# A change to a kernel

A Trainium2 kernel in raw Bass. Each change is traced through the code before it is run; then its result is given, and at the end why.

## The inputs

The reference program's inputs, by name, type and shape:

~~~text
x: float32 [8, 512, 32, 32]
L0_conv_gn_w: float32 [512]
L0_conv_gn_b: float32 [512]
L0_conv_qkv_w: float32 [1536, 512]
L0_conv_qkv_b: float32 [1536]
L0_conv_proj_w: float32 [512, 512]
L0_conv_proj_b: float32 [512]
L1_conv_w_qkv: float32 [1536, 512]
L1_conv_w_dw: float32 [1536, 1, 5, 5]
L1_conv_w_pw: float32 [192, 8, 8]
L1_conv_w_proj: float32 [512, 1024]
L1_conv_bn_gamma: float32 [512]
L1_conv_bn_beta: float32 [512]
~~~

## The kernel

This version passes the check below. Parts that the changes do not touch are left out, as marked.

~~~python
import numpy as np
import concourse.bass as bass
from concourse import mybir
from contextlib import ExitStack
FP32 = mybir.dt.float32
BF16 = mybir.dt.bfloat16
FP16 = mybir.dt.float16
ALU = mybir.AluOpType
ACT = mybir.ActivationFunctionType
AX = mybir.AxisListType
P = 128
B, C, SIDE = 8, 512, 32
N = SIDE * SIDE
HALF = 512
CT = C // P
NB = N // P
# ... lines 17 to 25 left out
BAND = 68
TABLE = 32 * 5 * BAND
# ... lines 28 to 30 left out
VK = P + HPT
class Chain:
    def __init__(self, eng, sem, base, per):
        self.eng, self.sem, self.base, self.per, self.n = eng, sem, base, per, 0
# ... lines 35 to 41 left out
WIDE = N + 2
def norm_and_qkv(nc, io, keep):
    UNITS = 12
    SLOTS = 3
    STAGES = 4
    with ExitStack() as ctx:
        sb = lambda name, shape, dt=FP32: ctx.enter_context(nc.sbuf_tensor(name, shape, dt))
        sem = lambda name: ctx.enter_context(nc.semaphore(name))
# ... lines 50 to 71 left out
        ps = [ctx.enter_context(nc.psum_tensor(f"ps_qkv{i}", [P, 2, HALF], FP32)) for i in range(SLOTS)]
# ... lines 73 to 106 left out
        with nc.Block() as block:
            @block.sync
            def _(sp):
# ... lines 110 to 120 left out
                def body(b, par, nxt, after):
                    for u in range(UNITS):
                        if u < 8:
                            sp.wait_ge(qk_evac, 8 * b + u + 1)
                            dst = io["qk_scr"][bass.ds(b, 1), u].rearrange("a p n -> p (a n)")
                        else:
                            sp.wait_ge(v_evac, 4 * b + u - 8 + 1 + 4)
                            j = 2 * (u - 8)
                            dst = io["v_scr"][bass.ds(b, 1), :, j:j + 2, :].rearrange("a p j n -> p (a j n)")
# ... lines 130 to 140 left out
            def _(pe):
# ... lines 142 to 147 left out
                def body(b, par, nxt, after):
                    pe.wait_ge(h_ready, CT * (b + 1))
                    for u in range(UNITS):
# ... lines 151 to 158 left out
                        slot = ps[u % SLOTS]
# ... lines 160 to 176 left out
            def _(act):
# ... lines 178 to 180 left out
                def normalise(b, par):
                    act.wait_ge(gn_affine, b + 1)
                    if not isinstance(b, int) or b >= 2:
                        act.wait_ge(unit_ready, UNITS * (b - 1))
                    for t in range(CT):
                        if not (isinstance(b, int) and b == 0 and t < 2):
                            act.wait_ge(h_ready, CT * b + t - 1)
                        for dst in (h32[t % 2][:], hh[par][:, t, :]):
                            last = nc.scalar.activation(dst, xs[par][:, t, :], ACT.Identity,
                                                        bias=shift[par][:, t:t + 1], scale=scale[par][:, t:t + 1])
                        last.then_inc(h_made, 1)
                def upper(c):
                    part = slice(c * C, (c + 1) * C)
                    act.wait_ge(w_in[c], 16)
                    nc.scalar.activation(w[:, :, part], w[:, :, part], ACT.Copy, scale=W_SCALE).then_inc(w_high, 1)
                    act.wait_ge(w_high, 2 * c + 1)
                    nc.scalar.activation(wh[:, :, part], w[:, :, part], ACT.Copy).then_inc(w_high, 1)
# ... lines 198 to 216 left out
            def _(dve):
# ... lines 218 to 247 left out
                def affine(b, par, ch):
# ... lines 249 to 256 left out
                    nc.vector.tensor_tensor(shift[par][:], gn_b[:], sq[:], ALU.subtract).then_inc(gn_affine, 1)
                def lower(c):
                    part = slice(c * C, (c + 1) * C)
                    dve.wait_ge(w_high, 2 * c + 2)
                    nc.vector.tensor_tensor(wl[:, :, part], w[:, :, part], wh[:, :, part], ALU.subtract).then_inc(w_split, 1)
# ... lines 262 to 270 left out
                def body(b, par, nxt, after):
# ... lines 272 to 274 left out
                    for u in range(UNITS):
                        st = stage[u % STAGES]
# ... lines 277 to 288 left out
                        nc.vector.tensor_reduce(keep["high"][:, u // 4, bass.ds(col, 1)], st[:], AX.X, ALU.max)
# ... lines 290 to 299 left out
            def _(pool):
# ... lines 301 to 304 left out
                def split(b, par):
                    for t in range(CT):
                        pool.wait_ge(h_made, CT * b + t + 1)
                        nc.gpsimd.tensor_tensor(hl[par][:, t, :], h32[t % 2][:], hh[par][:, t, :],
                                                ALU.subtract).then_inc(h_ready, 1)
                def fill_table():
                    pool.wait_ge(dw_in, 16)
                    pool.wait_ge(table_cleared, 1)
                    for g in range(4):
                        rows = slice(32 * g, 32 * (g + 1))
# ... lines 315 to 336 left out
def quant_params(nc, io, keep):
    with ExitStack() as ctx:
        sb = lambda name, shape, dt=FP32: ctx.enter_context(nc.sbuf_tensor(name, shape, dt))
# ... lines 340 to 347 left out
        with nc.Block() as block:
            @block.gpsimd
            def _(pool):
                pool.wait_ge(asked, 1)
                nc.gpsimd.partition_all_reduce(allx[:], own[:], P, bass.bass_isa.ReduceOp.max).then_inc(reduced, 1)
            @block.vector
            def _(dve):
# ... lines 355 to 358 left out
                link(nc.vector.tensor_reduce(own[:, 0:3], keep["high"][:], AX.X, ALU.max))
# ... lines 360 to 367 left out
                link(nc.vector.tensor_scalar(zp[:], zp[:], MAGIC, None, ALU.subtract))
# ... lines 369 to 372 left out
def attention0(nc, io, keep):
    MROWS = 3
    KA = D0 + MROWS
    VA = D0 + 1
# ... lines 377 to 382 stand in the diff
        w = sb("w_proj0", [P, CT, C])
        pbias = sb("proj0_bias", [P, CT])
        magic = sb("magic", [P, 2])
# ... lines 386 to 392 stand in the diff
        ex = [sb(f"exp{j}", [P, N]) for j in range(NB)]
        ex_lo = [sb(f"exp_lo{j}", [P, N], BF16) for j in range(NB)]
        part = [sb(f"max_parts{i}", [P, NB, 2]) for i in range(2)]
        rests = [sb(f"max_rests{i}", [P, NB, MROWS]) for i in range(2)]
        pieces = [t[:].bitcast(BF16)[:, :, 1::2] for t in rests]
        rden = sb("rden", [P, NB])
        oT = sb("o_t", [P, NB, P])
        oc = [sb(f"o_c{i}", [P, CT, N]) for i in range(2)]
        xr = sb("x_res", [P, CT, N])
        ys = [sb(f"y_stage{i}", [P, HALF]) for i in range(2)]
        xh = [sb(f"x1_high_stage{i}", [P, HALF], FP16) for i in range(2)]
        xl = [sb(f"x1_low_stage{i}", [P, HALF], FP16) for i in range(2)]
        ps_s = [ctx.enter_context(nc.psum_tensor(f"ps_s{i}", [P, HALF], FP32)) for i in range(2)]
        ps_x = [ctx.enter_context(nc.psum_tensor(f"ps_x{i}", [P, 2, HALF], FP32)) for i in range(2)]
        ps_o = ctx.enter_context(nc.psum_tensor("ps_o", [P, 2, HALF], FP32))
        sums = ps_o[:, :, 0:NB // 2 * VA].rearrange("p a (i c) -> p a i c", c=VA)
# ... lines 409 to 415 stand in the diff
        q_round = sem("c_q_round")
        q_int = sem("c_q_int")
# ... lines 418 to 424 left out
        x_evac = sem("c_x_evac")
        lo_made = sem("c_lo_made")
        rows_cleared = [sem(f"c_rows_cleared{i}") for i in range(4)]
# ... lines 428 to 433 stand in the diff
        def after(h, j, first, last):
            seq = []
            if j == 1 and h % 2 == 1 and not (first and h == 1):
                seq.append(("turn", (h - 3) // 2 % 4))
            if j == 3 and h > 0 and not first:
                seq.append(("proj", h - 1))
            if j == 5 and h == 7 and not first:
                seq.append(("proj", 7))
            if j == 6 and not (last and h == 7):
                seq.append(("rows", h))
            return seq
        def order(first, last):
            seq = []
# ... lines 447 to 472 stand in the diff
                nh, u = (h + 1, k) if k < 2 * NB else (h + 2, k - 2 * NB)
# ... lines 474 to 479 stand in the diff
            return t[:].bitcast(BF16)[:, 2 * i * P + 1:2 * (i + 1) * P:2]
        with nc.Block() as block:
            @block.gpsimd
            def _(pool):
# ... lines 484 to 490 stand in the diff
                    last = nc.gpsimd.memset(qa[i][:], 0.0)
                    if i % 2 == 1:
# ... lines 493 to 496 left out
                def remainder(b, h, j, n):
                    pool.wait_ge(x_evac, n)
                    nc.gpsimd.tensor_tensor(ex_lo[j][:], ex[j][:], ex[j][:].bitcast(BF16)[:, 1::2], ALU.subtract).then_inc(lo_made, 1)
                def max_pieces(b, h):
                    pc, up = rests[h % 2], pieces[h % 2]
                    pool.wait_ge(max_ready, 8 * b + h + 1)
                    nc.gpsimd.tensor_tensor(pc[:, :, 1], pc[:, :, 0], up[:, :, 0], ALU.subtract).then_inc(rest_made, 1)
                    pool.wait_ge(rest_made, 8 * b + h + 1)
                    nc.gpsimd.tensor_tensor(pc[:, :, 2], pc[:, :, 1], up[:, :, 1], ALU.subtract).then_inc(split_max, 1)
                max_pieces(0, 0)
                def body(b, par, first, last):
# ... lines 508 to 514 stand in the diff
            @block.sync
            def _(sp):
                for i in range(2):
# ... lines 518 to 527 stand in the diff
                    sp.dma_start(vf[:], io["v_scr"][bass.ds(b, 1)].rearrange("a p j n -> p (a j) n")).then_inc(v_in, 16)
                def load_x(b):
# ... lines 530 to 540 stand in the diff
                load_x(0)
                def body(b, par, first, last):
# ... lines 543 to 558 stand in the diff
                for i in range(2):
                    sp.wait_ge(out_st[i], 48 * (B - 1) * 4 + 48)
                sp.dma_start(keep["w_qkv1"][:], io["w_qkv1"][:, 0:P].rearrange("(t p) o -> p t o", p=P)).then_inc(keep["first_in"], 16)
# ... lines 562 to 568 stand in the diff
            def _(pe):
                def scores(b, h, u):
                    i, half = u // 2, u % 2
                    n = 128 * b + 16 * h + u
                    if u == 0:
                        pe.wait_ge(q_int, 16 * b + 4 * (h // 2) + 2 * (h % 2) + 2)
                        if not (isinstance(b, int) and b == 0 and h < 4):
                            pe.wait_ge(rows_cleared[(h + 1) % 4], 16 * (2 * b + (h - 3) // 4 + (1 if (h + 1) % 4 else 0)))
                    if not (isinstance(n, int) and n < 2):
                        pe.wait_ge(s_max, n - 1)
# ... lines 579 to 597 stand in the diff
                    last.then_inc(x_ready, 1)
                def weigh(b, par, h, j, n_exp):
                    pe.wait_ge(x_evac, n_exp)
                    pe.wait_ge(lo_made, 8 * (8 * b + h) + j + 1)
                    if j == 0:
                        if not (isinstance(b, int) and b == 0 and h == 0):
                            pe.wait_ge(o_norm, 8 * b + h)
                        if h == 0:
                            pe.wait_ge(v_round, VPARTS * (b + 1))
                    for i in range(NB):
                        for lo in range(2):
                            lhsT = ex_lo[j][:, i * P:(i + 1) * P] if lo else upper(ex[j], i)
                            last = nc.tensor.matmul(sums[:, i // 4, i % 4, :], lhsT, va[par][:, j, h, :],
# ... lines 611 to 627 stand in the diff
                        last = nc.tensor.matmul(slot[:, 0, :], w[:, t, ct * P:(ct + 1) * P], oc[par][:, t, cols],
                                                start=(t == 0), stop=(t == CT - 1))
                    last.then_inc(x_ready, 1)
                pe.wait_ge(prep, 2)
# ... lines 632 to 684 stand in the diff
                                         ACT.Identity, bias=magic[e * D0:(e + 1) * D0, 1:2]).then_inc(q_int, 1)
                def evac_rows(h, n, slot):
                    act.wait_ge(x_ready, n + 1)
                    nc.scalar.activation(qa[h % 4][D0:D0 + MROWS, :], flat(slot[D0:D0 + MROWS]),
                                         ACT.Copy).then_inc(x_evac, 1)
                def evac_turn(hp, par, n, slot):
# ... lines 691 to 713 stand in the diff
                            key = ("st", h, j)
                            if j == 0 and not (first and h == 0) and not (last and h > 4):
                                clear_rows(h)
                            act.wait_ge(x_ready, xnum(b, key, first) + 1)
                            if not (first and h == 0):
# ... lines 719 to 750 stand in the diff
                                            ALU.max, ALU.min).then_inc(q_round, 1)
                def quantise_v(b, par, stage, i, used):
                    rows = slice(2 * i, 2 * i + 2)
                    flat_v = vf[:, rows, :].rearrange("p j n -> p (j n)")
                    if stage == 0:
                        dve.wait_ge(v_in, 16 * (b + 1))
                        ch.done(nc.vector.tensor_scalar(flat_v, flat_v, keep["qinv"][:, 2:3], MAGIC, ALU.mult, ALU.add))
                    elif stage == 1:
# ... lines 759 to 761 left out
                    else:
# ... lines 763 to 765 left out
                        nc.vector.tensor_scalar(va[par][:, rows, :, 0:D0], vf[:, rows, :].rearrange("p j (h c) -> p j h c", c=D0),
                                                MAGIC, None, ALU.subtract).then_inc(v_round, 1)
# ... lines 768 to 770 left out
                                            ALU.max).then_inc(s_max, 1)
# ... lines 772 to 788 stand in the diff
                    ch.wait()
                    if n_turn is not None:
                        dve.wait_ge(x_ready, n_turn)
                    for a in range(2):
                        part_r = rden[:, 4 * a:4 * a + 4].unsqueeze(2).broadcast_to([P, NB // 2, D0])
                        last = nc.vector.tensor_tensor(oT[:, 4 * a:4 * a + 4, (h % 2) * D0:(h % 2 + 1) * D0], sums[:, a, :, 0:D0],
                                                       part_r, ALU.mult)
                    last.then_inc(o_norm, 1)
# ... lines 797 to 803 stand in the diff
                dve.wait_ge(prep, 3)
                for stage in range(3):
                    for i in range(VPARTS):
                        quantise_v(0, 0, stage, i, None)
# ... lines 808 to 817 stand in the diff
                    nonlocal ch
# ... lines 819 to 822 left out
                    for h in range(HEADS0):
# ... lines 824 to 850 stand in the diff
                        ch.close()
# ... lines 852 to 859 stand in the diff
    K, V, Q = range(3)
    RING = 3
    CHUNKS = 8
    TBUF = 3
    with ExitStack() as ctx:
        sb = lambda name, shape, dt=FP32: ctx.enter_context(nc.sbuf_tensor(name, shape, dt))
        sem = lambda name: ctx.enter_context(nc.semaphore(name))
        w32 = keep["w_qkv1"]
        wh = [sb(f"w_qkv1_high{i}", [P, CT, P], FP16) for i in range(2)]
        wl = [sb(f"w_qkv1_low{i}", [P, CT, P], FP16) for i in range(2)]
# ... lines 870 to 872 left out
        xh, xl = [[t[:, i] for t in keep["x_pair"]] for i in range(2)]
        raw = [sb(f"qkv1_{i}", [P, N]) for i in range(2)]
        img = keep["rows"][:].rearrange("p (c b y) -> p c b y", c=SIDE, y=PAD)
# ... lines 876 to 890 left out
        ps_x = [ctx.enter_context(nc.psum_tensor(f"ps1_x{i}", [P, 2, HALF], FP32)) for i in range(RING)]
        ps_y = ctx.enter_context(nc.psum_tensor("ps1_y", [P, HALF], FP32))
# ... lines 893 to 907 left out
        high_made = sem("d_high_made")
# ... lines 909 to 916 left out
        def step(u, b):
            j, kind = u // 3, u % 3
            seq = [("qkv", u, b)] if u < UN and b < B else []
# ... lines 920 to 946 left out
        for key in stages():
# ... lines 948 to 960 left out
        slot = lambda key: ps_x[ring[key] % RING]
# ... lines 962 to 967 left out
        with nc.Block() as block:
            @block.gpsimd
            def _(pool):
# ... lines 971 to 980 left out
                def store_k(half, j, b):
                    n = 16 * j + 8 * half + b
                    pool.wait_ge(act_evac, act_no[("point", 3 * j, b) if half else ("turn", 3 * j, b)] + 1)
# ... lines 984 to 1009 left out
            def _(sp):
# ... lines 1011 to 1013 left out
                def load_x1(u, b):
# ... lines 1015 to 1017 left out
                    sp.dma_start(xh[m % 2], io["x1_high"][b]).then_inc(x1_in[m % 2], 16)
                    sp.dma_start(xl[m % 2], io["x1_low"][b]).then_inc(x1_in[m % 2], 16)
# ... lines 1020 to 1026 left out
                def load_taps(m):
# ... lines 1028 to 1030 left out
                    for g in range(4):
                        src = bass.AP(io["tap_table"].tensor, (m // CHUNKS * 4 + g) * TABLE + c * 10 * BAND,
                                      [[1, 32], [TABLE // 2, 2], [1, 10 * BAND]])
                        sp.dma_start(tap[m % TBUF][32 * g:32 * (g + 1)], src).then_inc(tap_in[m % TBUF], 16)
                sp.dma_start(ident[:], io["ident"]).then_inc(ident_in, 16)
                load_x1(0, 1)
                for u in range(UN):
                    if u + 1 < UN:
                        load_w(u + 1)
                    for b in range(B):
# ... lines 1041 to 1043 left out
                        if u == 0 and b == 2:
                            sp.dma_start(mask[:], io["head_mask"]).then_inc(consts_in, 16)
                            for q in range(8):
                                h, l, g = q // 4, q // 2 % 2, q % 2
                                dst = slice(32 * (2 * h + l) + 16 * g, 32 * (2 * h + l) + 16 * g + 16)
                                src = slice(32 * (2 * g + l) + 16 * h, 32 * (2 * g + l) + 16 * h + 16)
                                sp.dma_start(pwc[dst], io["w_pw"][src]).then_inc(consts_in, 16)
# ... lines 1051 to 1057 left out
                    if u == UN - 1:
                        sp.wait_ge(x_ready, ring["qkv", u, B - 1] + 1)
                        src = io["w_proj1"].rearrange("(a t p) o -> a p t o", p=P, a=2)
# ... lines 1061 to 1076 left out
            def _(pe):
# ... lines 1078 to 1102 left out
                def turn(u, b):
                    key = ("turn", u, b)
                    free_slot(key)
                    if u == 0 and b == 0:
                        pe.wait_ge(ident_in, 16)
                    pe.wait_ge(act_evac, act_no["qkv", u, b] + 1)
                    for i in range(NB):
                        last = nc.tensor.transpose(slot(key)[:, i // 4, (i % 4) * P:(i % 4 + 1) * P],
                                                   raw[b % 2][:, i * P:(i + 1) * P], ident[:])
                    last.then_inc(x_ready, 1)
# ... lines 1113 to 1132 left out
                def point(u, b):
# ... lines 1134 to 1138 left out
                    src = cv[b % 2]
# ... lines 1140 to 1158 left out
                def outputs(half, j, b):
# ... lines 1160 to 1165 left out
                    for i in range(NB):
                        dst = slot(key)[:, i // 3, (i % 3) * VK:(i % 3 + 1) * VK] if i < 6 else ps_y[:, (i - 6) * VK:(i - 5) * VK]
# ... lines 1168 to 1229 left out
                def high(half, j, b):
                    key = ("back", half, j, b)
                    n = back_no[key]
                    act.wait_ge(x_ready, ring[key] + 1)
                    if n >= 2:
                        act.wait_ge(a_stored[n % 2], 32 * (n // 2))
                    nc.scalar.activation(ah[n % 2][:], flat(slot(key)[:]), ACT.Copy).then_inc(high_made, 1)
# ... lines 1237 to 1368 left out
def project_and_normalise(nc, io, keep):
# ... lines 1370 to 1373 left out
    CP = CT // 2
    with ExitStack() as ctx:
        sb = lambda name, shape, dt=FP32: ctx.enter_context(nc.sbuf_tensor(name, shape, dt))
        sem = lambda name: ctx.enter_context(nc.semaphore(name))
# ... lines 1378 to 1389 left out
        ps = [ctx.enter_context(nc.psum_tensor(f"ps_y{i}", [P, HALF], FP32)) for i in range(BANKS)]
# ... lines 1391 to 1396 left out
        y_made = sem("e_y_made")
# ... lines 1398 to 1443 left out
                def normalise(p, b):
                    act.wait_ge(affine_ready, p + 1)
                    for c in range(CP):
                        ct = CP * p + c
                        nc.scalar.activation(y[p][:, b, c, :], y[p][:, b, c, :], ACT.Identity,
                                             bias=shift[:, ct:ct + 1], scale=scale[:, ct:ct + 1]).then_inc(scaled, 1)
# ... lines 1450 to 1510 left out
                def store(p, b):
                    pool.wait_ge(added, CP * (B * p + b + 1))
                    dst = io["out"][b].rearrange("(t p) n -> p t n", p=P)[:, CP * p:CP * (p + 1), :]
                    pool.dma_start(dst, y[p][:, b]).then_inc(stored[b % 2], 16)
# ... lines 1515 to 1541 left out
        keep = {}
        sb = lambda name, shape: ctx.enter_context(nc.sbuf_tensor(name, shape, FP32))
# ... lines 1544 to 1565 left out
        keep["rows"] = sb("rows_of_x", [P, SIDE * B * PAD])
# ... lines 1567 to 1569 left out
    rows = keep["rows"][:, 0:8 * N].bitcast(FP16).rearrange("p (a t n) -> p a t n", a=4, n=HALF)
# ... lines 1571 to 1575 left out
def kernel(x, L0_conv_gn_w, L0_conv_gn_b, L0_conv_qkv_w, L0_conv_qkv_b, L0_conv_proj_w, L0_conv_proj_b,
# ... lines 1577 to 1607 left out
    feeds, io = {}, {}
# ... lines 1609 to 1611 left out
        io[name] = (nc.dram_tensor("in_" + name, a.shape, mybir.dt.from_np(a.dtype), kind="ExternalInput").ap())
    io["qk_scr"] = nc.dram_tensor("qk_scr", (B, 8, P, N), FP32, kind="Internal").ap()
    io["v_scr"] = nc.dram_tensor("v_scr", (B, P, NB, C), FP32, kind="Internal").ap()
    io["x1_scr"] = nc.dram_tensor("x1_scr", (B, P, CT, N), FP32, kind="Internal").ap()
    io["x1_high"] = nc.dram_tensor("x1_high", (B, P, CT, N), FP16, kind="Internal").ap()
    io["x1_low"] = nc.dram_tensor("x1_low", (B, P, CT, N), FP16, kind="Internal").ap()
# ... lines 1618 to 1622 left out
~~~

## The check

Each version is built for the chip and then run in the instruction-level simulator with its race detector on. The run must end, and the outputs must be finite and agree with the reference within bounds. A version can fail by a data race, a semaphore race, a deadlock, NaN or inf, wrong values, a read of memory that it has not written, or a refusal by the build. The simulator fills memory that was never written with NaN and refuses most reads of bytes that still belong to an earlier tile.

## Change 1, to the kernel above

~~~diff
--- before.py
+++ after.py
@@ -377,6 +377,7 @@
     LAG = 4
     AHEAD = 8
     VPARTS = 4
+    INTS = (3, 5)
     with ExitStack() as ctx:
         sb = lambda name, shape, dt=FP32: ctx.enter_context(nc.sbuf_tensor(name, shape, dt))
         sem = lambda name: ctx.enter_context(nc.semaphore(name))
@@ -386,7 +387,9 @@
         zero_rows = sb("zero_rows", [P, N], BF16)
         ident = sb("ident", [P, P])
         identb = sb("identb", [P, P], BF16)
-        qf, kf, vf = keep["q_pair"], keep["k_pair"], keep["v_in"]
+        qf = [keep["q_pair"], sb("q_pair1", [P, WIDE])]
+        kf = [keep["k_pair"], sb("k_pair1", [P, WIDE])]
+        vf = keep["v_in"]
         qa = [sb(f"q_int{i}", [P, N], BF16) for i in range(4)]
         ka = [sb(f"k_int{i}", [P, N], BF16) for i in range(4)]
         va = [sb(f"v_int{i}", [P, NB, HEADS0, VA], BF16) for i in range(2)]
@@ -409,7 +412,7 @@
         ident_in = sem("c_ident_in")
         proj_in = sem("c_proj_in")
         ident_cast = sem("c_ident_cast")
-        q_in, v_in = keep["q_in"], keep["v_read"]
+        q_in, v_in = [keep["q_in"], sem("c_q_in1")], keep["v_read"]
         xr_in = sem("c_xr_in")
         prep = sem("c_prep")
         q_scaled = sem("c_q_scaled")
@@ -428,6 +431,7 @@
         av_done = sem("c_av_done")
         o_norm = sem("c_o_norm")
         y_made = sem("c_y_made")
+        high_made = sem("c_high_made")
         res_done = sem("c_res_done")
         out_st = [sem(f"c_out{i}") for i in range(2)]
         chain = sem("c_chain")
@@ -447,26 +451,35 @@
             for h in range(HEADS0):
                 for j in range(NB):
                     seq += [("st", h, j)] + after(h, j, first, last)
-            return {k: i for i, k in enumerate(seq)}
-        at_first, at_mid, at_last = order(True, False), order(False, False), order(False, True)
-        XPER = len(at_mid)
-        MISSING = XPER - len(at_first)
+            return seq
+        seq_first, seq_mid, seq_last = order(True, False), order(False, False), order(False, True)
+        by_act = lambda seq: [k for k in seq if k[0] != "proj"]
+        XPER, EPER = len(seq_mid), len(by_act(seq_mid))
+        XMISS, EMISS = XPER - len(seq_first), EPER - len(by_act(seq_first))
         assert XPER % 2 == 0
+        def keys(b, first=False):
+            return seq_first if first else seq_last if isinstance(b, int) and b == B - 1 else seq_mid
         def xpos(b, key, first=False):
-            if first:
-                return 1 + at_first[key]
-            return 1 - MISSING + (at_last if isinstance(b, int) and b == B - 1 else at_mid)[key]
+            return (1 if first else 1 - XMISS) + keys(b, first).index(key)
         def xnum(b, key, first=False):
             return xpos(b, key, True) if first else b * XPER + xpos(b, key)
+        def emptied(b, key, first=False):
+            n = by_act(keys(b, first)).index(key) + 1
+            return 1 + n if first else b * EPER + 1 - EMISS + n
         def xslot(b, key, first):
             return ps_x[xpos(b, key, first) % 2]
-        TAIL = 1 - MISSING + (B - 1) * XPER + len(at_last)
+        TAIL = 1 - XMISS + (B - 1) * XPER + len(seq_last)
+        TAIL_EMPTIED = 1 - EMISS + (B - 1) * EPER + len(by_act(seq_last))
         def samples(eng, body):
             body(0, 0, True, False)
             with eng.Fori(0, (B - 2) // 2) as i:
                 body(2 * i + 1, 1, False, False)
                 body(2 * i + 2, 0, False, False)
             body(B - 1, (B - 1) % 2, False, True)
+        def lows(h, j, first):
+            if first or h == 0:
+                return []
+            return [h - 1] if j == 6 else [7] if j == 7 and h == 7 else []
         def halves(b, h, j, last):
             out = []
             for k in (2 * j + AHEAD, 2 * j + AHEAD + 1):
@@ -474,6 +487,7 @@
                 if not (last and nh >= HEADS0):
                     out.append((b, nh, u) if nh < HEADS0 else (b + 1, nh - HEADS0, u))
             return out
+        tail = [(t[:, 0:HALF], t[:, HALF:3 * HALF // 2].bitcast(FP16), t[:, 3 * HALF // 2:N].bitcast(FP16)) for t in ex]
         def flat(t):
             return t.rearrange("p a n -> p (a n)")
         def upper(t, i):
@@ -484,7 +498,7 @@
                 nc.gpsimd.memset(magic[:, 0:1], MAGIC)
                 nc.gpsimd.memset(magic[:, 1:2], -MAGIC)
                 nc.gpsimd.memset(zero_rows[:], 0.0)
-                for buf in (qf, kf):
+                for buf in qf + kf:
                     nc.gpsimd.memset(buf[:, N:WIDE], 0.0)
                 for i in range(4):
                     nc.gpsimd.memset(ka[i][:], 1.0)
@@ -508,7 +522,7 @@
                     for h in range(HEADS0):
                         nb_, nh = (b, h + 1) if h < 7 else (b + 1, 0)
                         for j in range(NB):
-                            remainder(b, h, j, xnum(b, ("st", h, j), first) + 1)
+                            remainder(b, h, j, emptied(b, ("st", h, j), first))
                             if j == 3 and not (last and h == 7):
                                 max_pieces(nb_, nh)
                 samples(pool, body)
@@ -518,10 +532,11 @@
                     sp.sem_inc(out_st[i], 48)
                 sp.dma_start(ident[:], io["ident"]).then_inc(ident_in, 16)
                 def load_pair(b, hp, g):
-                    if not (isinstance(g, int) and g == 0):
-                        sp.wait_ge(q_int, 4 * g)
-                    sp.dma_start(qf[:, 0:N], io["qk_scr"][bass.ds(b, 1), hp].rearrange("a p n -> p (a n)")).then_inc(q_in, 16)
-                    sp.dma_start(kf[:, 0:N], io["qk_scr"][bass.ds(b, 1), 4 + hp].rearrange("a p n -> p (a n)")).then_inc(q_in, 16)
+                    i = hp % 2
+                    if not (isinstance(g, int) and g < 2):
+                        sp.wait_ge(q_int, 4 * (g - 1))
+                    sp.dma_start(qf[i][:, 0:N], io["qk_scr"][bass.ds(b, 1), hp].rearrange("a p n -> p (a n)")).then_inc(q_in[i], 16)
+                    sp.dma_start(kf[i][:, 0:N], io["qk_scr"][bass.ds(b, 1), 4 + hp].rearrange("a p n -> p (a n)")).then_inc(q_in[i], 16)
                 def load_v(b):
                     if not (isinstance(b, int) and b == 0):
                         sp.wait_ge(v_round, VPARTS * b)
@@ -530,11 +545,11 @@
                     if not (isinstance(b, int) and b == 0):
                         sp.wait_ge(res_done, 8 * b)
                     sp.dma_start(xr[:], io["x"][bass.ds(b, 1)].rearrange("a (t p) n -> p (a t) n", p=P)).then_inc(xr_in, 16)
-                def store(b, m):
+                def store(b, m, staged=None):
                     sp.wait_ge(res_done, 8 * b + m + 1)
-                    for name, src in (("x1_scr", ys), ("x1_high", xh), ("x1_low", xl)):
+                    for name, src in zip(("x1_scr", "x1_high", "x1_low"), staged or (ys[m % 2][:], xh[m % 2][:], xl[m % 2][:])):
                         dst = io[name][bass.ds(b, 1), :, m // 2, (m % 2) * HALF:(m % 2 + 1) * HALF]
-                        sp.dma_start(dst.rearrange("a p n -> p (a n)"), src[m % 2][:]).then_inc(out_st[m % 2], 16)
+                        sp.dma_start(dst.rearrange("a p n -> p (a n)"), src).then_inc(out_st[m % 2], 16)
                 load_pair(0, 1, 1)
                 sp.dma_start(pbias[:], io["proj0_bias"]).then_inc(proj_in, 16)
                 sp.dma_start(w[:], io["w_proj0"].rearrange("(t p) o -> p t o", p=P)).then_inc(proj_in, 16)
@@ -543,16 +558,15 @@
                     if not last:
                         load_v(b + 1)
                     load_pair(b, 2, 4 * b + 2)
+                    load_pair(b, 3, 4 * b + 3)
                     stores = (lambda ms: None) if first else (lambda ms: [store(b - 1, m) for m in ms])
                     stores([0])
-                    load_pair(b, 3, 4 * b + 3)
+                    if not last:
+                        load_pair(b + 1, 0, 4 * b + 4)
                     stores([1, 2])
                     if not last:
-                        load_pair(b + 1, 0, 4 * b + 4)
-                    stores([3, 4])
-                    if not last:
                         load_pair(b + 1, 1, 4 * b + 5)
-                    stores([5, 6, 7])
+                    stores([3, 4, 5, 6, 7])
                     if not first:
                         load_x(b)
                 samples(sp, body)
@@ -562,7 +576,7 @@
                 sp.dma_start(keep["x_pair"][0][:, 0], io["x1_high"][0]).then_inc(keep["first_in"], 16)
                 sp.dma_start(keep["x_pair"][0][:, 1], io["x1_low"][0]).then_inc(keep["first_in"], 16)
                 for m in range(8):
-                    store(B - 1, m)
+                    store(B - 1, m, tail[m])
                 for i in range(2):
                     sp.wait_ge(out_st[i], 48 * B * 4 + 48)
             @block.tensor
@@ -579,19 +593,26 @@
                     nc.tensor.matmul(ps_s[half][:], qa[h % 4][:, i * P:(i + 1) * P],
                                      ka[h % 4][:, half * HALF:(half + 1) * HALF],
                                      start=True, stop=True).then_inc(s_ready, 1)
-                def free_x(n):
-                    if not (isinstance(n, int) and n < 2):
-                        pe.wait_ge(x_evac, n - 1)
-                def rows(b, h, n, slot):
-                    free_x(n)
+                def free_x(b, key, first):
+                    seq = keys(b, first)
+                    i = seq.index(key)
+                    if i >= 2 and seq[i - 2][0] == "proj":
+                        pe.wait_ge(y_made, 8 * (b - 1) + seq[i - 2][1] + 1)
+                    elif i >= 2:
+                        pe.wait_ge(x_evac, emptied(b, seq[i - 2], first))
+                    elif first and i == 1:
+                        pe.wait_ge(x_evac, 1)
+                    elif not first:
+                        pe.wait_ge(x_evac, b * EPER + 1 - EMISS - 1 + i)
+                def rows(b, h, slot):
                     pe.wait_ge(split_max, 8 * b + h + 1)
                     for i in range(NB):
                         last = nc.tensor.matmul(slot[D0:D0 + MROWS, i // 4, (i % 4) * P:(i % 4 + 1) * P],
                                                 pieces[h % 2][:, i, :], identb[:], start=True, stop=True)
                     last.then_inc(x_ready, 1)
                 def shifted(b, h, j, first):
-                    n, slot = xnum(b, ("st", h, j), first), xslot(b, ("st", h, j), first)
-                    free_x(n)
+                    slot = xslot(b, ("st", h, j), first)
+                    free_x(b, ("st", h, j), first)
                     for half in range(2):
                         last = nc.tensor.matmul(slot[:, half, :], ka[h % 4][:, j * P:(j + 1) * P],
                                                 qa[h % 4][:, half * HALF:(half + 1) * HALF], start=True, stop=True)
@@ -611,17 +632,15 @@
                                                     start=(j == 0 and i % 4 == 0 and not lo), stop=(j == NB - 1 and lo == 1),
                                                     skip_group_check=True)
                     last.then_inc(av_done, 1)
-                def turn(heads, n, slot):
-                    free_x(n)
+                def turn(heads, slot):
                     pe.wait_ge(o_norm, heads)
                     for i in range(NB):
                         last = nc.tensor.transpose(slot[:, i // 4, (i % 4) * P:(i % 4 + 1) * P], oT[:, i, :], ident[:])
                     last.then_inc(x_ready, 1)
-                def project(m, par, n, slot, n_turn):
-                    free_x(n)
+                def project(m, par, slot, turned):
                     if m == 0:
                         pe.wait_ge(proj_in, 2 * 16)
-                        pe.wait_ge(x_evac, n_turn + 1)
+                        pe.wait_ge(x_evac, turned)
                     ct, half = m // 2, m % 2
                     cols = slice(half * HALF, (half + 1) * HALF)
                     for t in range(CT):
@@ -632,53 +651,60 @@
                 pe.wait_ge(ident_cast, 1)
                 for u in range(2 * NB):
                     scores(0, 0, u)
-                rows(0, 0, 0, ps_x[0])
+                rows(0, 0, ps_x[0])
                 for u in range(AHEAD):
                     scores(0, 1, u)
                 def body(b, par, first, last):
                     for h in range(HEADS0):
                         nb_, nh = (b, h + 1) if h < 7 else (b + 1, 0)
                         if h == 0 and not first:
-                            pe.wait_ge(x_evac, xnum(b - 1, ("rows", 7)) + 1)
+                            pe.wait_ge(x_evac, emptied(b - 1, ("rows", 7)))
                         elif h == 0:
                             pe.wait_ge(x_evac, 1)
                         else:
-                            pe.wait_ge(x_evac, xnum(b, ("rows", h - 1), first) + 1)
+                            pe.wait_ge(x_evac, emptied(b, ("rows", h - 1), first))
                         for j in range(NB):
                             shifted(b, h, j, first)
                             if j >= LAG:
-                                weigh(b, par, h, j - LAG, xnum(b, ("st", h, j - LAG), first) + 1)
+                                weigh(b, par, h, j - LAG, emptied(b, ("st", h, j - LAG), first))
                             elif h > 0:
-                                weigh(b, par, h - 1, NB + j - LAG, xnum(b, ("st", h - 1, NB + j - LAG), first) + 1)
+                                weigh(b, par, h - 1, NB + j - LAG, emptied(b, ("st", h - 1, NB + j - LAG), first))
                             elif not first:
-                                weigh(b - 1, 1 - par, 7, NB + j - LAG, xnum(b - 1, ("st", 7, NB + j - LAG)) + 1)
+                                weigh(b - 1, 1 - par, 7, NB + j - LAG, emptied(b - 1, ("st", 7, NB + j - LAG)))
                             for half in halves(b, h, j, last):
                                 scores(*half)
                             for key in after(h, j, first, last):
-                                n, slot = xnum(b, key, first), xslot(b, key, first)
+                                slot = xslot(b, key, first)
+                                free_x(b, key, first)
                                 if key[0] == "turn":
-                                    turn(8 * b + h - 1, n, slot)
+                                    turn(8 * b + h - 1, slot)
                                 elif key[0] == "proj":
-                                    project(key[1], 1 - par, n, slot, xnum(b, ("turn", 3), first))
+                                    project(key[1], 1 - par, slot, emptied(b, ("turn", 3)))
                                 else:
-                                    rows(nb_, nh, n, slot)
+                                    rows(nb_, nh, slot)
                 samples(pe, body)
                 for j in range(NB - LAG, NB):
-                    weigh(B - 1, (B - 1) % 2, 7, j, xnum(B - 1, ("st", 7, j)) + 1)
-                turn(8 * B, TAIL, ps_x[TAIL % 2])
+                    weigh(B - 1, (B - 1) % 2, 7, j, emptied(B - 1, ("st", 7, j)))
+                pe.wait_ge(x_evac, TAIL_EMPTIED - 1)
+                turn(8 * B, ps_x[TAIL % 2])
                 for m in range(8):
-                    project(m, (B - 1) % 2, TAIL + 1 + m, ps_x[(TAIL + 1 + m) % 2], TAIL)
+                    if m < 2:
+                        pe.wait_ge(x_evac, TAIL_EMPTIED + m)
+                    else:
+                        pe.wait_ge(y_made, 8 * (B - 1) + m - 1)
+                    project(m, (B - 1) % 2, ps_x[(TAIL + 1 + m) % 2], TAIL_EMPTIED + 1)
             @block.scalar
             def _(act):
-                def scale_pair(g, m):
-                    buf = (qf, kf)[m]
-                    act.wait_ge(q_in, 32 * (g + 1))
+                def scale_pair(g, hp, m):
+                    buf = (qf, kf)[m][hp % 2]
+                    act.wait_ge(q_in[hp % 2], 32 * ((g - hp % 2) // 2 + 1) if isinstance(g, int) else 16 * (g - hp % 2) + 32)
                     nc.scalar.activation(buf[:, 0:N], buf[:, 0:N], ACT.Identity, bias=magic[:, 0:1],
                                          scale=keep["qinv"][:, m:m + 1]).then_inc(q_scaled, 1)
                 def clear_rows(h):
                     act.dma_start(qa[(h + 3) % 4][D0:D0 + MROWS, :], zero_rows[0:MROWS, :]).then_inc(rows_cleared[h % 4], 16)
-                def integers(h, m, g):
+                def integers(h, m, g, hp):
                     src, dst = ((qf, qa), (kf, ka))[m]
+                    src = src[hp % 2]
                     e = h % 2
                     act.wait_ge(q_round, 2 * g + m + 1)
                     nc.scalar.activation(dst[h % 4][0:D0, :], src[e * D0:(e + 1) * D0, 0:N],
@@ -691,23 +717,23 @@
                     act.wait_ge(x_ready, n + 1)
                     nc.scalar.activation(oc[par][:, hp, :], flat(slot[:]), ACT.Copy,
                                          scale=keep["qscale"][:, 2:3]).then_inc(x_evac, 1)
-                def high(b, m):
+                def high(b, m, dst, src):
                     act.wait_ge(y_made, 8 * b + m + 1)
-                    nc.scalar.activation(xh[m % 2][:], ys[m % 2][:], ACT.Copy).then_inc(x_evac, 1)
+                    nc.scalar.activation(dst, src, ACT.Copy).then_inc(high_made, 1)
                 act.wait_ge(ident_in, 16)
                 nc.scalar.activation(identb[:], ident[:], ACT.Copy).then_inc(ident_cast, 1)
                 act.wait_ge(prep, 2)
                 for m in range(2):
-                    scale_pair(0, m)
+                    scale_pair(0, 0, m)
                 for h in range(2):
                     for m in range(2):
-                        integers(h, m, 0)
+                        integers(h, m, 0, 0)
                 for m in range(2):
-                    scale_pair(1, m)
+                    scale_pair(1, 1, m)
                 evac_rows(0, 0, ps_x[0])
                 for h in range(2, 4):
                     for m in range(2):
-                        integers(h, m, 1)
+                        integers(h, m, 1, 1)
                 def body(b, par, first, last):
                     for h in range(HEADS0):
                         for j in range(NB):
@@ -719,32 +745,32 @@
                                 act.wait_ge(av_done, 64 * b + 8 * (h - 1) + j + 1)
                             nc.scalar.activation(ex[j][:], flat(xslot(b, key, first)[:]), ACT.Exp,
                                                  scale=keep["score_scale"][:]).then_inc(x_evac, 1)
-                            if j == 3 and h % 2 == 1 and not (last and h >= 5):
-                                for m in range(2):
-                                    integers(h + 3, m, 4 * b + (h + 3) // 2)
-                            if j == 3 and h % 2 == 0 and not (first and h == 0) and not (last and h == 6):
-                                for m in range(2):
-                                    integers(h + 3, m, 4 * b + (h + 2) // 2)
+                            if j in INTS and h % 2 == 1 and not (last and h >= 5):
+                                integers(h + 3, INTS.index(j), 4 * b + (h + 3) // 2, (h + 3) // 2)
+                            if j in INTS and h % 2 == 0 and not (first and h == 0) and not (last and h == 6):
+                                integers(h + 3, INTS.index(j), 4 * b + (h + 2) // 2, (h + 2) // 2)
                             for key in after(h, j, first, last):
                                 n, slot = xnum(b, key, first), xslot(b, key, first)
                                 if key[0] == "turn":
                                     evac_turn(key[1], 1 - par if h == 1 else par, n, slot)
-                                elif key[0] == "proj":
-                                    high(b - 1, key[1])
-                                else:
+                                elif key[0] == "rows":
                                     evac_rows((h + 1) % 8, n, slot)
+                            if not first and j == 4 and h > 0:
+                                high(b - 1, h - 1, xh[(h - 1) % 2][:], ys[(h - 1) % 2][:])
+                            if not first and j == 6 and h == 7:
+                                high(b - 1, 7, xh[1][:], ys[1][:])
                             if h % 2 == 0 and j == 7 and not (last and h >= 4):
-                                scale_pair(4 * b + (h + 4) // 2, 0)
+                                scale_pair(4 * b + (h + 4) // 2, (h + 4) // 2, 0)
                             if h % 2 == 1 and j == 0 and not (last and h >= 5):
-                                scale_pair(4 * b + (h + 3) // 2, 1)
+                                scale_pair(4 * b + (h + 3) // 2, (h + 3) // 2, 1)
                 samples(act, body)
                 evac_turn(3, (B - 1) % 2, TAIL, ps_x[TAIL % 2])
                 for m in range(8):
-                    high(B - 1, m)
+                    high(B - 1, m, tail[m][1], tail[m][0])
             @block.vector
             def _(dve):
-                def quantise(g, m):
-                    buf = (qf, kf)[m]
+                def quantise(g, hp, m):
+                    buf = (qf, kf)[m][hp % 2]
                     dve.wait_ge(q_scaled, 2 * g + m + 1)
                     nc.vector.tensor_scalar(buf[:].rearrange("p (a n) -> p a n", a=19), buf[:].rearrange("p (a n) -> p a n", a=27),
                                             keep["qlow"][:, m:m + 1], keep["qhigh"][:, m:m + 1],
@@ -772,17 +798,18 @@
                 def max_of_parts(b, h):
                     dve.wait_ge(s_max, 128 * b + 16 * h + 16)
                     nc.vector.tensor_reduce(rests[h % 2][:, :, 0], part[h % 2][:], AX.X, ALU.max, negate=True).then_inc(max_ready, 1)
-                def residual(b, m, n, slot):
+                def residual(b, m, n, slot, dst, staged):
                     dve.wait_ge(x_ready, n + 1)
                     if m == 0:
                         dve.wait_ge(xr_in, 16 * (b + 1))
-                    dve.wait_ge(out_st[m % 2], 48 * (4 * b + m // 2) + 48)
+                    if staged:
+                        dve.wait_ge(out_st[m % 2], 48 * (4 * b + m // 2) + 48)
                     res = xr[:, m // 2, (m % 2) * HALF:(m % 2 + 1) * HALF]
-                    nc.vector.scalar_tensor_tensor(ys[m % 2][:], slot[:, 0, :], pbias[:, m // 2:m // 2 + 1], res,
+                    nc.vector.scalar_tensor_tensor(dst, slot[:, 0, :], pbias[:, m // 2:m // 2 + 1], res,
                                                    ALU.add, ALU.add).then_inc(y_made, 1)
-                def residual_low(m, n):
-                    dve.wait_ge(x_evac, n)
-                    nc.vector.tensor_tensor(xl[m % 2][:], ys[m % 2][:], xh[m % 2][:], ALU.subtract).then_inc(res_done, 1)
+                def residual_low(b, m, dst, src, upper_part):
+                    dve.wait_ge(high_made, 8 * b + m + 1)
+                    nc.vector.tensor_tensor(dst, src, upper_part, ALU.subtract).then_inc(res_done, 1)
                 def normalise(g, h, n_turn):
                     dve.wait_ge(av_done, 8 * g + 8)
                     ch.done(nc.vector.reciprocal(rden[:].rearrange("p (a i) -> p a i", a=2), sums[:, :, :, D0]))
@@ -797,7 +824,7 @@
                 PRO = 2 * VPARTS
                 ch = Chain(dve, chain, 0, PRO)
                 for m in range(2):
-                    quantise(0, m)
+                    quantise(0, 0, m)
                 for u in range(2 * NB):
                     maxima(0, 0, u)
                 max_of_parts(0, 0)
@@ -808,10 +835,10 @@
                 for u in range(AHEAD):
                     maxima(0, 1, u)
                 for m in range(2):
-                    quantise(1, m)
+                    quantise(1, 1, m)
                 ch.close()
                 dve.wait_ge(proj_in, 2 * 16)
-                VSTEPS = (0, 1, 2, 6)
+                VSTEPS = (0, 1, 2, 5)
                 PER = 2 * VPARTS + 8
                 FIRST = PER - 1
                 def body(b, par, first, last):
@@ -824,27 +851,23 @@
                         nb_, nh = (b, h + 1) if h < 7 else (b + 1, 0)
                         ph = (h - 1) % 8
                         for j in range(NB):
+                            if j == 3 and not (first and h == 0):
+                                n_turn = None
+                                if ph % 2 == 0 and not (first and ph == 0):
+                                    n_turn = xnum(b, ("turn", (h - 3) // 2 % 4), first) + 1
+                                normalise(8 * b + h - 1, ph, n_turn)
                             for half in halves(b, h, j, last):
                                 maxima(*half)
-                            if j == 3:
-                                if not (last and h == 7):
-                                    max_of_parts(nb_, nh)
-                                if not (first and h == 0):
-                                    n_turn = None
-                                    if ph % 2 == 0 and not (first and ph == 0):
-                                        n_turn = xnum(b, ("turn", (h - 3) // 2 % 4), first) + 1
-                                    normalise(8 * b + h - 1, ph, n_turn)
-                            if not first:
-                                if j == (0 if h == 7 else 3) and h > 1:
-                                    residual_low(h - 2, xnum(b, ("proj", h - 2)) + 1)
-                                if j == 3 and h > 0 or j == 5 and h == 7:
-                                    key = ("proj", h - 1 if j == 3 else 7)
-                                    residual(b - 1, key[1], xnum(b, key), xslot(b, key, first))
-                                if j in (5, 7) and h == 7:
-                                    m = 6 + (j == 7)
-                                    residual_low(m, xnum(b, ("proj", m)) + 1)
+                            if j == 3 and not (last and h == 7):
+                                max_of_parts(nb_, nh)
+                            for key in after(h, j, first, last):
+                                if key[0] == "proj":
+                                    m = key[1]
+                                    residual(b - 1, m, xnum(b, key), xslot(b, key, first), ys[m % 2][:], True)
+                            for m in lows(h, j, first):
+                                residual_low(b - 1, m, xl[m % 2][:], ys[m % 2][:], xh[m % 2][:])
                             if j in (1, 2) and h % 2 == 1 and not (last and h >= 5):
-                                quantise(4 * b + (h + 3) // 2, j - 1)
+                                quantise(4 * b + (h + 3) // 2, (h + 3) // 2, j - 1)
                             if j in VSTEPS and h in (2, 4, 6) and not last:
                                 quantise_v(b + 1, 1 - par, h // 2 - 1, VSTEPS.index(j), None if first else 64 * b)
                     if not last:
@@ -852,8 +875,10 @@
                 samples(dve, body)
                 normalise(8 * B - 1, 7, None)
                 for m in range(8):
-                    residual(B - 1, m, TAIL + 1 + m, ps_x[(TAIL + 1 + m) % 2])
-                    residual_low(m, TAIL + 1 + m + 1)
+                    residual(B - 1, m, TAIL + 1 + m, ps_x[(TAIL + 1 + m) % 2], tail[m][0], False)
+                    if m > 0:
+                        residual_low(B - 1, m - 1, tail[m - 1][2], tail[m - 1][0], tail[m - 1][1])
+                residual_low(B - 1, 7, tail[7][2], tail[7][0], tail[7][1])
 def linear_attention(nc, io, keep):
     UN = 12
     HT = 4
~~~

### Trace

1. Hunks in order.
 - `INTS` spreads `integers` over j=3 and j=5.
 - `qf`, `kf` become two buffers each: two new SBUF tensors of [P,1026] FP32, 8208 bytes per partition in all. `q_in` becomes two semaphores, and `high_made` is new.
 - `order` returns lists. `emptied` numbers `x_evac` without projections. `lows`, `tail` and `TAIL_EMPTIED` are new.
 - Pool: the pad memsets cover four buffers, and `remainder` waits on `emptied`.
 - SP: `load_pair` picks buffer hp%2 and waits one pair less; loads and stores are reordered; final stores read `tail`.
 - PE: `free_x` chooses between `x_evac` and `y_made`.
 - ACT: `high` increments `high_made`, at new places.
 - DVE: `normalise` moves ahead of `maxima`; `residual` and `residual_low` take buffers; `VSTEPS` ends in 5.

2. Counts. The first sample has 64 st, 3 turns and 8 rows, so 75 keys. A middle sample has 64+4+8+8=84, the last 83. So XPER=84, EPER=76, XMISS=9, EMISS=1. The initial `evac_rows(0, 0, ps_x[0])` makes `x_evac` 1. `emptied` gives 2 for the first st and 76 at the end of sample 0. For b=1 it gives 76+n, so the first st is 77. ACT increments `x_evac` per exp, turn and rows in `by_act` order, and `high` no longer does. The numbering agrees.

3. Sample 0 is also named through the middle formula, by `emptied(b - 1, ("rows", 7))` at b=1. The middle n of rows 7 is 75, giving 75. In `seq_first` it is key 74, so 1+74=75. The missing turn lies earlier, so late keys agree.

4. Is a PSUM slot ever overwritten before it is read? Slot parity follows xpos, and `free_x` looks at `seq[i - 2]`. For st3, proj, st4, st5, the st5 matmul waits `y_made` ≥ 8*(b-1)+m+1, which `residual` increments as it reads the slot. At h=7 the order is st5, proj7, st6, rows7, st7, so rows7 waits proj7's `y_made` and st7 waits st6. At i=0 of sample b=1 the previous user is rows 7, needing 75; `b * EPER + 1 - EMISS - 1 + i` = 75. At i=1 it is 76, st(7,7). In sample 0, i=0 uses the untouched ps_x[1], and i=1 waits `x_evac` 1 for the prologue rows. Every reuse has its reader's semaphore.

5. The tail. TAIL = 1-9+588+83 = 663 and TAIL_EMPTIED = 532+75 = 607. The last list ends st6, st7. The turn waits 606 (st6). Project 0 waits 607 (st7), project 1 waits 608 (turn), and its `turned` value is 608. Project m≥2 waits `y_made` ≥ 56+m-1, the residual of m-2. All match.

6. Can `load_pair` overwrite a pair still in use? Pair g reuses pair g-2's buffer. Four `integers` calls per pair give `q_int` = 4*(g-1) once pairs 0..g-2 are read; the wait is `4 * (g - 1)`. With g<2 the buffers are fresh. Pair 1 starts early on its own buffer and its own semaphore. ACT waits 32 for g=1, 64 for g=2, and 16*(g-p)+32 in the loop, the same number. Because the next load on a semaphore follows `q_int`, no later DMA can fill an earlier wait.

7. `quantise` reads `buf[:]` to column 1026. Are the new pads written? `for buf in qf + kf` memsets N:WIDE on Pool ahead of the `memset(qa[i][:])` series, and DVE waits `prep` 3. The increment line itself is left out, but it follows those memsets. Columns 0:N come from the DMA and `scale_pair`.

8. `INTS`. At odd h=1, `quantise` runs on DVE at j=1, 2 and `integers(4, ...)` on ACT at j=3 (q), j=5 (k). PE first uses head 4 in `scores` at (2,4), waiting `q_int` 16b+10, which is the k integer at (1,5). Head 7 is made at (4,5) and first scored at (5,4). The overwritten qa/ka belong to head h-1; ACT has by then waited on `x_ready` for st(h,3), later on PE than every matmul that reads them.

9. Does the SP order deadlock? Pair 4b+2 needs 16b+4, met in the previous sample. Pair 4b+3 needs 16b+8, head 3 at (0,5). Store 0 needs `residual_low` at (1,6). Pair 4b+4 needs 16b+12, at (2,5), and is wanted at (4,7). Stores 1, 2 complete after (3,6). Pair 4b+5 needs 16b+16, at (4,5), and is wanted at (6,7). Residual 2 at (3,3) needs store 0, residual 3 at (4,3) store 1, residual 5 at (6,3) store 3; each is ahead of it. `load_x(b)` follows `res_done` 8*b, when DVE has read the old `xr`. No cycle appears.

10. `high` at (h,4) waits `y_made` from `residual` at DVE (h,3). `residual_low` at (h,6) waits `high_made`. For m=7 the places are (7,5), (7,6), (7,7). `high_made` rises 0..7 in m order, so 8*b+m+1 is the right target. Writing xh[m%2] is safe: `residual` m has waited `out_st` for store m-2, which itself followed `residual_low`. That same chain covers `xl` and `ys`.

11. `normalise` before `maxima(j=3)` waits `av_done` 8g+8, the `weigh` of block 7 that PE issues at (h,3) before that trip's scores. Scores at j=2 need only maxima of j≤2, which DVE has done. The turn of (h,1) precedes it. `max_of_parts` still follows the maxima of u=14, 15. PE's `weigh` of block 0 at (h,4) waits `o_norm`, now earlier. The chain count stays 8 normalisations plus 8 quantise steps.

12. `tail` reuses ex[m]: FP32 bytes 0..2047, FP16 2048..3071, FP16 3072..4095. The pieces are disjoint and 512 elements each. Who still reads ex[m]? Pool's `remainder` and PE's `weigh`. DVE passes `normalise(8 * B - 1, 7, None)`, which waits `av_done` 512, the last `weigh`, and each `weigh` waited `lo_made`. ACT writes its part after `y_made`, so it inherits that order. Dropping the `out_st` wait is sound since no tail piece is used twice. SP's wait for `48 * (B - 1) * 4 + 48` precedes the tail stores, and the final wait wants the full total of 48*B*4+48, so overlapping increments cannot satisfy either too soon.

13. Operands: `scalar_tensor_tensor` has one PSUM input and an SBUF output; `high` casts FP32 to FP16 in SBUF. DMA source dtypes match x1_scr, x1_high and x1_low. Space: attention0's printed tensors plus 8208 bytes come to about 163 KB of the roughly 208 KiB the Trainium skill gives as usable on its SBUF page. The kept tensors and their overlaps are left out, so the total cannot be formed; a refusal for space is the residual doubt.

14. Weighing: no ordering or count fault was found. The riskiest new access is the tail residual writing ex[m] without `out_st`; `dve.wait_ge(av_done, 8 * g + 8)` with g=63 closes it. Next is PE reusing projection slots, closed by `pe.wait_ge(y_made, 8 * (b - 1) + seq[i - 2][1] + 1)`. The forecast is a pass, with SBUF space as the main unseen risk.

Verdict before the run: it passes the check (chance of passing: 86 in 100).

### Result

The version passed the check. It also gave the right result on a Trainium2 chip.

## Why change 1 passed

A near version deadlocked:

~~~text
DeadlockException: Deadlock detected!
simulate(): machine quiescent with 24 timeline(s) still parked — deadlock:
  core 0 I-14357: parked on SemWait { wait: SyncWait { sync_type: semaphore, id: 156, ant_name: Some("c_x_ready"), wait_mode: sem_ge_reg, wait_value: None, wait_reg: Some("Activation_tmp_14354") }, receive_overhead_ns: 8 }
  core 0 I-16503: parked on SemWait { wait: SyncWait { sync_type: semaphore, id: 151, ant_name: Some("c_s_ready"), wait_mode: sem_ge_reg, wait_value: None, wait_reg: Some("DVE_tmp_16500") }, receive_overhead_ns: 7 }
[cut]
~~~

From that version to this one:

~~~diff
--- before.py
+++ after.py
@@ -523,5 +523,5 @@
                         nb_, nh = (b, h + 1) if h < 7 else (b + 1, 0)
                         for j in range(NB):
-                            remainder(b, h, j, xnum(b, ("st", h, j), first) + 1)
+                            remainder(b, h, j, emptied(b, ("st", h, j), first))
                             if j == 3 and not (last and h == 7):
                                 max_pieces(nb_, nh)
~~~

The easiest break is the meaning of `x_evac`. `high` now increments `high_made`, so projections no longer count on `x_evac`, while `xnum` still counts them for `x_ready`. Every wait on `x_evac` must therefore use the numbering of `emptied`. Pool's `remainder(b, h, j, emptied(b, ("st", h, j), first))` does.

The near version passed `xnum(...) + 1`. In sample 0 there is no projection and both numbers agree. In sample 1 `xnum` gains one per projection.

By the code, at h=5, j=3 of b=1, four projections have passed: the near wait is 132, the right one 128. After that exp come j=4, 5, 6 (129 to 131), and the 132nd increment belongs to `evac_rows`. Its matmuls wait on `split_max`, which `max_pieces` raises only after this same `remainder`. Pool, PE and ACT then wait in a ring.

The message fits: ACT parked on `c_x_ready`, likely for those rows, and DVE on `c_s_ready`, likely for the next scores. Both use a register, as loop samples do. The part of it printed here does not name the iteration or show the Pool and PE waits. The deciding rule, that a wait must count only increments some engine still makes, comes from the code. The passing run shows no chip rule, but this version also ran correctly on a chip.

The trace in hindsight. Step 2 decided it: it recounted 75, 84 and 83 keys, EPER 76, and saw that `high` leaves `x_evac`. Steps 3 to 5 carried that numbering through `free_x` and the tail (607, 663), and recount correctly. `remainder` got no step of its own; step 2's agreement of `emptied` with the increments covers it, and the ring through `max_pieces` was not traced. Step 7 rested on a left-out `prep` increment, and step 13 left space open for want of the kept tensors; the passing build settles space.

To carry over. When one kind of event moves off a shared semaphore, renumber every wait on that semaphore on every engine, and test the first iteration where old and new numbers differ, since sample 0 here hid the gap.
